# A change to a kernel

A Trainium2 kernel in Tile. Each change is traced through the code before it is run; then its result is given, and at the end why.

## The inputs

From the reference program:

~~~python
kernel_name = 'mk_conv_preact_d4_conv_nchw192_6d5073'
~~~

The reference program's inputs, by name, type and shape:

~~~text
x: float32 [2, 192, 96, 96]
L0_conv_w_reduce: float32 [180, 192]
L0_conv_b_reduce: float32 [180]
L0_conv_w_offset: float32 [360, 180]
L0_conv_b_offset: float32 [360]
L0_conv_w_dcnw: float32 [180, 180, 3, 3]
L0_conv_b_dcnw: float32 [180]
L0_conv_w_dcnh: float32 [180, 180, 3, 3]
L0_conv_b_dcnh: float32 [180]
L0_conv_w_expand: float32 [192, 180]
L0_conv_b_expand: float32 [192]
L0_conv_w_attn: float32 [2, 180]
L0_conv_b_attn: float32 [2]
L1_conv_merge_w: float32 [192, 192, 1, 1]
L1_conv_merge_b: float32 [192]
L2_conv_Wk: float32 [192, 192]
L2_conv_Wv: float32 [192, 192]
L2_conv_Wr: float32 [192, 192]
L2_conv_Wo: float32 [192, 192]
L2_conv_ln_g: float32 [192]
L2_conv_ln_b: float32 [192]
L2_conv_w_decay: float32 [192]
L2_conv_u: float32 [192]
L3_conv_W_in: float32 [768, 192]
L3_conv_conv_w: float32 [384, 1, 4]
L3_conv_conv_b: float32 [384]
L3_conv_W_x: float32 [44, 384]
L3_conv_W_dt: float32 [384, 12]
L3_conv_b_dt: float32 [384]
L3_conv_A_log: float32 [384, 16]
L3_conv_D: float32 [384]
L3_conv_W_out: float32 [192, 384]
~~~

## The kernel

This version passes the check below. Parts that the changes do not touch are left out, as marked.

~~~python
from contextlib import ExitStack
import concourse.bass as bass
from concourse import mybir
from concourse.masks import make_identity
F32 = mybir.dt.float32
I32 = mybir.dt.int32
AF = mybir.ActivationFunctionType
ALU = mybir.AluOpType
AX = mybir.AxisListType
PSUM = bass.MemoryType.PSUM
DRAM = bass.MemoryType.DRAM
B, C, H, W = 2, 192, 96, 96
HW = H * W
P = 128
CH = 96
CM, MH = 180, 90
G, CG, KK = 10, 18, 9
NS = 2 * G * KK
# ... lines 19 to 36 left out
FEW = 4
N512 = HW // 512
KCH = -(-G * KK * CG // P)
EPS = 1e-5
# ... lines 41 to 46 left out
class Net:
    def __init__(self, tc, ctx, ins):
        self.tc, self.nc, self.ins = tc, tc.nc, ins
        nc = self.nc
        self.const = ctx.enter_context(tc.tile_pool(name="const", bufs=1))
        self.dram = ctx.enter_context(tc.tile_pool(name="dram", bufs=1, space=DRAM))
        self.ident = self.const.tile([P, P], F32, name="ident")
        make_identity(nc, self.ident)
        self.eps = self.const.tile([P, 1], F32, name="eps")
        nc.vector.memset(self.eps, EPS)
# ... lines 57 to 65 left out
    def gn(self, layer, b, stats):
# ... lines 67 to 69 left out
        with tc.tile_pool(name=f"gn{layer}{b}", bufs=1) as sm, tc.tile_pool(
            name=f"gnp{layer}{b}", bufs=1, space=PSUM
        ) as ps:
# ... lines 73 to 75 left out
            pm = ps.tile([CH, 2], F32, name="pm")
            nc.tensor.matmul(pm, self.gmat, mv[:, :, 0], start=True, stop=True)
            mean = sm.tile([CH, 2], F32, name="mean")
            nc.vector.tensor_copy(mean, pm)
# ... lines 80 to 83 left out
            pv = ps.tile([CH, 2], F32, name="pv")
            nc.tensor.matmul(pv, self.gmat, d, start=True, stop=True)
            sd = sm.tile([CH, 2], F32, name="sd")
            nc.scalar.activation(sd, pv, AF.Sqrt, bias=self.eps[:CH])
# ... lines 88 to 95 left out
    def stats_of(self, src, b, stats):
        nc, tc = self.nc, self.tc
        with tc.tile_pool(name=f"st{b}", bufs=4 - 2 * b) as sb:
# ... lines 99 to 107 left out
    def layer0(self, x, out):
        nc, tc, ins = self.nc, self.tc, self.ins
        new = [self.new_stats(1, b) for b in range(B)]
        with ExitStack() as ctx:
            wp = ctx.enter_context(tc.tile_pool(name="w0", bufs=1))
# ... lines 113 to 120 left out
            far = wp.tile([1, B], I32, name="far")
            sums = [self.dram.tile([2, CM], F32, name=f"sums_d{b}") for b in range(B)]
            with tc.tile_pool(name="wn0", bufs=1) as wn:
# ... lines 124 to 127 left out
                wall, bias = self.reduce_constants(wn, xp_d, o_d)
                with tc.tile_pool(name="r0", bufs=4) as sb, tc.tile_pool(
                    name="r0p", bufs=6, space=PSUM
                ) as ps:
# ... lines 132 to 134 left out
                    for i, _ in enumerate(
                        self.reduce0(
                            x[0], gns[0], wall, bias, xp_d[0], o_d[0], sb, ps, "pr", nc.scalar
# ... lines 138 to 144 left out
                with tc.tile_pool(name="r1", bufs=2) as sb:
                    aside = (x[1], gns[1], wall, bias, xp_d[1], o_d[1], sb)
                    self.near0(0, xp_d[0], o_d[0], u_d[0], f_d[0], sums[0], far, top[0], con, aside)
                self.near0(1, xp_d[1], o_d[1], u_d[1], f_d[1], sums[1], far, top[1], con)
            for b in range(B):
                rv = nc.values_load(far[0:1, b : b + 1], min_val=0, max_val=1)
                with tc.If(rv > 0):
                    self.far0(b, xp_d[b], o_d[b], f_d[b], sums[b])
            we = ctx.enter_context(tc.tile_pool(name="we0", bufs=1))
            wex = self.load(
                "w_exp", [MH, 2, C], ins["w_exp"].rearrange("(k p) o -> p k o", k=2), we
# ... lines 156 to 161 left out
            for b in range(B):
                few = (top[b], at_d, u_d[b], xp_d[b])
                self.expand0(b, x, out, f_d[b], sums[b], few, wex, bex, wat, bat, new[b])
        return new
    def reduce_constants(self, wn, xp_d, o_d):
        nc, tc, ins = self.nc, self.tc, self.ins
        wall = wn.tile([CH, 2, CM + 2 * NS], F32, name="wall")
        bias = wn.tile([P, CM + 2 * NS], F32, name="bias")
        with tc.tile_pool(name="wr0", bufs=1) as wr, tc.tile_pool(
            name="wrp0", bufs=2, space=PSUM
        ) as ps:
# ... lines 173 to 180 left out
            nc.vector.tensor_copy(
                bias[:, :CM].rearrange("p (e q c) -> p e q c", e=2, c=CG),
# ... lines 183 to 199 left out
            for k in range(2):
                back = wr.tile([MH, 2, CH], F32, name="back")
                for m in range(2):
                    pt = ps.tile([P, 2 * NS], F32, name="pt")
# ... lines 204 to 206 left out
                    nc.vector.tensor_copy(back[:, m], pt[:MH, :CH])
                pt = ps.tile([P, 2 * NS], F32, name="pt")
                for m in range(2):
                    nc.tensor.matmul(pt[:CH], back[:, m], woff[:, m], start=m == 0, stop=m == 1)
# ... lines 211 to 213 left out
            pt = ps.tile([P, 2 * NS], F32, name="pt")
            for m in range(2):
                nc.tensor.matmul(pt, many[:, m], woff[:, m], start=m == 0, stop=m == 1)
            nc.vector.tensor_copy(bias[:, CM:], pt)
# ... lines 218 to 241 left out
        return wall, bias
    def reduce0(self, x, gn, wall, bias, xp_d, o_d, sb, ps, name, queue):
# ... lines 244 to 250 left out
        for p0 in range(0, HW, P):
# ... lines 252 to 260 left out
            for i in range(2):
                pr = ps.tile([P, 512], F32, name=name)
                for k in range(2):
                    nc.tensor.matmul(
                        pr[:, :cut],
# ... lines 266 to 270 left out
                prs.append(pr)
            yield
            pr = prs[0]
            nc.vector.tensor_tensor(xk[:, :CM], pr[:, :CM], bias[:, :CM], ALU.add)
            nc.vector.tensor_tensor(
                xk[:, CW : CW + cut - CM], pr[:, CM:cut], bias[:, CM:cut], ALU.add
            )
            nc.vector.tensor_tensor(
                xk[:, CW + cut - CM :], prs[1][:, :cut], bias[:, cut:], ALU.add
# ... lines 280 to 297 left out
        at = (first + (a - 1) * W - 1) * 2 * NS + 3 * a * c
# ... lines 299 to 303 left out
    def near_constants(self, wn, at_d):
# ... lines 305 to 307 left out
        with tc.tile_pool(name="pl0", bufs=1) as tmp:
# ... lines 309 to 319 left out
            def count(out, v, step, n):
                nc.vector.memset(out, 0.0)
                for i in range(1, n):
                    nc.vector.tensor_scalar(ge, v, float(step * i), None, ALU.is_ge)
                    nc.vector.tensor_tensor(out, out, ge, ALU.add)
            raw = self.load("b_off", [P, 2 * NS], rows_of(ins["b_off"], P), tmp)
            at = tmp.tile([P, len(TILES), 4], F32, name="at")
            inner = tmp.tile([P, 2], F32, name="inner")
            whole = tmp.tile([P, 1], F32, name="whole")
            for kind, (rows, columns) in enumerate(TILES):
                row, column = at[:, kind, 0:1], at[:, kind, 2:3]
                count(row, lane, columns, rows)
                nc.vector.scalar_tensor_tensor(
                    column, row, float(-columns), lane, ALU.mult, ALU.add
                )
                for a, (v, n) in enumerate(((row, rows), (column, columns))):
                    first = at[:, kind, 2 * a + 1 : 2 * a + 2]
                    count(whole, v, PS, n // PS)
                    nc.vector.tensor_scalar(
                        first, whole, float(PS), float(-REACH), ALU.mult, ALU.add
# ... lines 340 to 358 left out
            nc.vector.memset(corner[:, 0, nt : nt + 3], float(W - 1))
            ramp(corner[:, 1, nt : nt + 3], [[32, 3]], -1)
            ramp(corner[:, 0, nt + 3 :], [[32, 4]], -1)
            nc.vector.memset(corner[:, 1, nt + 3 :], float(W - 1))
# ... lines 363 to 374 left out
        for w in range(WS):
            nc.vector.memset(step[:, w : w + 1], float(w))
# ... lines 377 to 407 left out
        for cv in range(2):
            for c in range(0, CM, CO):
                for half in range(2):
                    lo, hi = max(c, half * MH), min(c + CO, half * MH + MH)
                    if lo < hi:
                        nc.gpsimd.dma_start(
                            out=bo[cv * CO + lo - c : cv * CO + hi - c, c // CO : c // CO + 1],
                            in_=ins["b_dcn"][lo - half * MH : hi - half * MH, cv, half : half + 1],
# ... lines 416 to 418 left out
    def near0(self, b, xp_d, o_d, u_d, f_d, sums, far, top, con, aside=None):
        nc, tc = self.nc, self.tc
        with ExitStack() as ctx:
            sb = ctx.enter_context(tc.tile_pool(name=f"n0{b}", bufs=2))
            s1 = ctx.enter_context(tc.tile_pool(name=f"n0s{b}", bufs=1))
            ss = ctx.enter_context(tc.tile_pool(name=f"n0t{b}", bufs=3))
            s4 = ctx.enter_context(tc.tile_pool(name=f"n0u{b}", bufs=3))
            sv = ctx.enter_context(tc.tile_pool(name=f"n0v{b}", bufs=3))
            sh = ctx.enter_context(tc.tile_pool(name=f"n0h{b}", bufs=3))
            pst = ctx.enter_context(tc.tile_pool(name=f"n0q{b}", bufs=5, space=PSUM))
            psf = ctx.enter_context(tc.tile_pool(name=f"n0f{b}", bufs=1, space=PSUM))
            tot = s1.tile([P, NO, STRIPS + 1], F32, name="tot")
            lst = s1.tile([P, NT, 8], F32, name="lst")
            origin = FRAME - REACH
            def positions(kind, tile, y0, x0):
# ... lines 434 to 458 left out
                away = s1.tile([P, 2, NS], F32, name="away")
                nc.scalar.activation(away, u, AF.Abs, bias=con["mid"])
                yield
                out = s1.tile([P, NS], F32, name="out")
# ... lines 463 to 468 left out
            def hats(u, l, ng):
# ... lines 470 to 481 left out
                nc.scalar.activation(hs, hs, AF.Relu, bias=con["ones"], scale=-1.0)
# ... lines 483 to 505 left out
            def turn(sp):
# ... lines 507 to 510 left out
                    pt = pst.tile([P, 512], F32, name="pt").rearrange("p (s w) -> p s w", w=LT)
# ... lines 512 to 526 left out
            def sample(sts, xw, l, kind, parts, patches):
# ... lines 528 to 538 left out
                for i in range(min(4, len(patches))):
                    j = i % together
                    if j == 0:
                        pvs = [pst.tile([P, 512], F32, name="pt") for e in range(2)]
                    for h in range(nh):
                        win, r0, c0, nr, ncol, _, _ = patches[4 * h + i]
                        w = n * nr * ncol
                        for q in range(2):
# ... lines 547 to 549 left out
                            for e in range(2):
                                nc.tensor.matmul(
# ... lines 552 to 555 left out
                                    )[:, s0 : s0 + n, r0 : r0 + nr, c0 : c0 + ncol],
# ... lines 557 to 624 left out
            def done(i, fa, ed):
                first = 8 * i - 2
                lo, hi = max(first, 0), min(first + 8, H)
                r0, n = lo - first, hi - lo
                nc.vector.tensor_tensor(
                    fa[:, :, r0 : r0 + n, W:],
                    fa[:, :, r0 : r0 + n, W:],
# ... lines 632 to 634 left out
                rows = fa[:, :, r0 : r0 + n, 2 : 2 + W]
# ... lines 636 to 651 left out
            fa = s1.tile([P, 3, 10, W + 4], F32, name="fa")
            nc.gpsimd.memset(fa, 0.0)
            ed = s1.tile([P, 3, H + 4, 4], F32, name="ed")
# ... lines 655 to 694 left out
            ctx.enter_context(
# ... lines 696 to 729 left out
            sts = {0: [turn(sps[0]), turn(sps[1])]}
# ... lines 731 to 745 left out
            for k, (n, l) in enumerate(stages):
# ... lines 747 to 761 left out
                if k + 1 < len(stages):
                    sts[k + 1] = [turn(sps[turned])]
# ... lines 764 to 767 left out
                if l == 0:
# ... lines 769 to 771 left out
                    half = parts[1] * parts[2]
                    main, more = (
                        v[:, : parts[0] * m * half].rearrange("p (h s n) -> p h s n", s=m, n=half)
# ... lines 775 to 784 left out
                if two:
                    sts[k + 1].append(turn(sps[turned]))
# ... lines 787 to 797 left out
            total = s1.tile([P, NO], F32, name="total")
            nc.vector.tensor_reduce(total, tot, AX.X, ALU.add)
            nc.vector.scalar_tensor_tensor(
                total, con["bo"], float(HW), total, ALU.mult, ALU.add
            )
            for c in range(NO):
                for cv in range(2):
                    m = min(CO, CM - c * CO)
                    nc.sync.dma_start(
                        out=sums[cv, c * CO : c * CO + m].unsqueeze(1),
                        in_=total[cv * CO : cv * CO + m, c : c + 1],
                    )
            more = s1.tile([P, 2], F32, name="more")
# ... lines 811 to 824 left out
            m1 = s1.tile([P, 1], F32, name="m1")
            nc.vector.tensor_reduce(m1, more, AX.X, ALU.max)
            pm = pst.tile([P, 512], F32, name="pt")
            nc.tensor.transpose(pm[0:1, :P], m1, self.ident)
            m2 = s1.tile([1, 1], F32, name="m2")
            nc.vector.tensor_reduce(m2, pm[0:1, :P], AX.X, ALU.max)
            nc.vector.tensor_scalar(m2, m2, 0.0, None, ALU.is_gt)
            nc.vector.tensor_copy(far[:, b : b + 1], m2)
            pm = pst.tile([P, 512], F32, name="pt")
            nc.tensor.matmul(pm[:, 0:1], con["one"], m2, start=True, stop=True)
            none = s1.tile([P, 1], F32, name="none")
            nc.vector.tensor_scalar(none, pm[:, 0:1], -1.0, 1.0, ALU.mult, ALU.add)
            nc.vector.tensor_scalar(top, top, none, None, ALU.mult)
    def far0(self, b, xp_d, o_d, f_d, sums_d):
        nc, tc, ins = self.nc, self.tc, self.ins
        S = G * KK
        with ExitStack() as ctx:
            wp = ctx.enter_context(tc.tile_pool(name=f"w0f{b}", bufs=1))
            sb = ctx.enter_context(tc.tile_pool(name=f"d0{b}", bufs=1))
            pst = ctx.enter_context(tc.tile_pool(name=f"d0t{b}", bufs=2, space=PSUM))
            psf = ctx.enter_context(tc.tile_pool(name=f"d0f{b}", bufs=2, space=PSUM))
# ... lines 846 to 862 left out
            sums = wp.tile([MH, 2, 2], F32, name="sums")
            nc.vector.memset(sums, 0.0)
# ... lines 865 to 883 left out
            with tc.For_i(0, HW // P, 1) as ti:
# ... lines 885 to 910 left out
                nc.vector.tensor_scalar(pos, pos, 0.0, float(W + 1), ALU.max, ALU.min)
# ... lines 912 to 933 left out
                nc.vector.scalar_tensor_tensor(
                    row, lo[:, 0], float(QW), lo[:, 1], ALU.mult, ALU.add
                )
                idx = sb.tile([P, NS], I32, name="idx")
                nc.vector.scalar_tensor_tensor(idx, row, float(G), groups, ALU.mult, ALU.add)
                for cv in range(2):
# ... lines 940 to 962 left out
                        pt = pst.tile([P, 4, P], F32, name="pt")
# ... lines 964 to 982 left out
                    for m in range(2):
                        nc.scalar.activation(
                            f[:, m], pf[:, m], AF.Identity, bias=bd[:, cv, m : m + 1]
# ... lines 986 to 988 left out
                    nc.vector.tensor_tensor(
                        sums[:, :, cv : cv + 1], sums[:, :, cv : cv + 1], part, ALU.add
# ... lines 991 to 995 left out
            for cv in range(2):
                nc.sync.dma_start(
                    out=sums_d[cv].rearrange("(k p) -> p k", k=2), in_=sums[:, :, cv]
                )
    def missed0(self, b, few, sm, sb):
# ... lines 1001 to 1017 left out
        def plus(x, by, y):
            out = new(x.shape[2:])
            nc.vector.scalar_tensor_tensor(out, x, float(by), y, ALU.mult, ALU.add)
# ... lines 1021 to 1041 left out
        key = top[:, :FEW]
        on = scalar(key, 0.0, ALU.is_gt)
        tile_, s = split(key, 256)
# ... lines 1045 to 1054 left out
        nc.vector.tensor_scalar(row, tile_, float(LT), lane, ALU.mult, ALU.add)
# ... lines 1056 to 1064 left out
        ipos = [whole(first), whole(scalar(first, float(NS), ALU.add))]
# ... lines 1066 to 1077 left out
        spot, weight, inside, at = None, [], [], []
        for i in range(2):
            c = scalar(low, float(i), ALU.add)
# ... lines 1081 to 1090 left out
        on = both(on, both(valid[:, :, 0], valid[:, :, 1], ALU.mult), ALU.mult)
        spot = plus(out[:, :, 0], W, out[:, :, 1])
        share = new((4,))
        got = sm.tile([P, FEW, 4, CW], F32, name="got")
        for k in range(4):
# ... lines 1096 to 1104 left out
            index = whole(
                scalar(
                    plus(at[i][:, :, 0], PITCH, at[j][:, :, 1]),
                    float(FRAME * PITCH + FRAME),
# ... lines 1109 to 1118 left out
        turn = sm.tile([P, G], F32, name="turn")
        nc.gpsimd.iota(
            turn,
# ... lines 1122 to 1127 left out
        nc.vector.tensor_tensor(
            mask,
            turn.unsqueeze(1).to_broadcast([P, FEW, G]),
# ... lines 1131 to 1154 left out
    def expand0(self, b, x, out, f_d, sums, few, wex, bex, wat, bat, new):
        nc, tc = self.nc, self.tc
        T = 512
        with tc.tile_pool(name=f"e0{b}", bufs=3) as sb, tc.tile_pool(
            name=f"e0s{b}", bufs=1
        ) as sm, tc.tile_pool(name=f"e0p{b}", bufs=4, space=PSUM) as ps, tc.tile_pool(
            name=f"e0q{b}", bufs=1, space=PSUM
        ) as pa:
# ... lines 1163 to 1165 left out
            for cv in range(2):
                nc.sync.dma_start(
                    out=total[:, :, cv], in_=sums[cv].rearrange("(k p) -> p k", k=2)
# ... lines 1169 to 1197 left out
            nc.scalar.activation(lg, lg, AF.Exp)
            nc.vector.tensor_tensor(top, lg[:, 0:1], lg[:, 1:2], ALU.add)
            nc.vector.reciprocal(top, top)
            at = sm.tile([P, 2], F32, name="at")
# ... lines 1202 to 1205 left out
            extra = sm.tile([P, FEW, C], F32, name="extra")
            for r in range(FEW):
# ... lines 1208 to 1215 left out
                for k in range(2):
                    nc.tensor.matmul(pd[:, :C], dt[:, k], wex[:, k], start=k == 0, stop=k == 1)
                nc.vector.tensor_scalar(
                    extra[:, r], pd[:, :C], share[:, r : r + 1], None, ALU.mult
                )
            line = sm.tile([P, T], F32, name="line")
# ... lines 1222 to 1228 left out
            for n in range(HW // T):
# ... lines 1230 to 1239 left out
                nc.scalar.activation(mix, ft[:, 1], AF.Copy, scale=at[:MH, 0:1])
# ... lines 1241 to 1248 left out
                nc.vector.tensor_scalar(spot, spot, float(-T), None, ALU.add)
# ... lines 1250 to 1273 left out
    def layer1(self, x, out, stats):
        nc, tc = self.nc, self.tc
        R = 16
        T = R * W
        new = [self.new_stats(2, b) for b in range(B)]
        gns = [self.gn(1, b, stats[b]) for b in range(B)]
        with tc.tile_pool(name="w1", bufs=1) as wp, tc.tile_pool(
            name="l1", bufs=2
        ) as sb, tc.tile_pool(name="l1p", bufs=4, space=PSUM) as ps:
            wm = self.load_halves("w_merge", C, wp)
# ... lines 1284 to 1313 left out
                        )
                        nc.vector.scalar_tensor_tensor(
                            t[:, k], pad[:, k, 1 : R + 1, mid], 5.0, ud, ALU.mult, ALU.subtract
                        )
                        nc.vector.tensor_tensor(t[:, k], t[:, k], lr, ALU.subtract)
                    y = sb.tile([CH, 2, T], F32, name="y")
                    tf = t.rearrange("p k y x -> p k (y x)")
                    xf = xt.rearrange("p k y x -> p k (y x)")
                    for i in range(T // 512):
                        cols = slice(i * 512, (i + 1) * 512)
                        for m in range(2):
                            pe = ps.tile([CH, 512], F32, name="pe")
                            for k in range(2):
                                nc.tensor.matmul(
                                    pe,
                                    wm[:, k, m * CH : (m + 1) * CH],
                                    tf[:, k, cols],
                                    start=k == 0,
                                    stop=k == 1,
                                )
                            nc.vector.scalar_tensor_tensor(
                                y[:, m, cols],
                                pe,
                                bm[:, m : m + 1],
                                xf[:, m, W + i * 512 : W + (i + 1) * 512],
                                ALU.add,
                                ALU.add,
                            )
                            nc.vector.bn_stats(
                                new[b][:, m, r // R * (T // 512) + i, :], y[:, m, cols]
                            )
                    nc.scalar.dma_start(
                        out=halves(out[b])[:, :, r * W : r * W + T], in_=y
                    )
        return new
    def layer2(self, x, out, stats):
        nc, tc, ins = self.nc, self.tc, self.ins
        T = 512
        NC = HW // T
        HP = P // 2
        FAR = 60.0
        new = [self.new_stats(3, b) for b in range(B)]
        gns = [self.gn(2, b, stats[b]) for b in range(B)]
        with ExitStack() as ctx:
            wp = ctx.enter_context(tc.tile_pool(name="w2", bufs=1))
            sb = ctx.enter_context(tc.tile_pool(name="l2", bufs=2))
# ... lines 1360 to 1369 stand in the diff
                src = ins[name]
                nc.sync.dma_start(out=t[:CH, 0:1], in_=src[:, 0:1])
                nc.sync.dma_start(out=t[CH:, 0:1], in_=src[: P - CH, 1:2])
                for e in range(2):
                    nc.sync.dma_start(out=t[e * HP : (e + 1) * HP, 1:2], in_=src[P - CH :, 1:2])
                return t
            u, ew, ln_g, ln_b = (packed(n) for n in ("u", "w_decay", "ln_g", "ln_b"))
            nc.scalar.activation(ew, ew, AF.Exp)
            w = wp.tile([P, 2], F32, name="w")
            nc.vector.tensor_scalar(w, ew, -1.0, None, ALU.mult)
            nu = wp.tile([P, 2], F32, name="nu")
            nc.vector.tensor_scalar(nu, u, -1.0, None, ALU.mult)
            less = wp.tile([P, P], F32, name="less")
            nc.vector.memset(less, -1.0 / C)
            center = wp.tile([P, P], F32, name="center")
            nc.vector.tensor_tensor(center, self.ident, less, ALU.add)
            mean = wp.tile([P, 3, 2], F32, name="mean")
            nc.vector.memset(mean, 0.0)
            turn = wp.tile([2, 3, P], F32, name="turn")
            for g in range(2):
                nc.vector.memset(mean[:, g, g : g + 1], 1.0 / C)
                nc.vector.memset(mean[g * HP : (g + 1) * HP, 2, g : g + 1], 1.0 / C)
            for g in range(3):
                pt = pm.tile([P, T], F32, name="pm")
                nc.tensor.transpose(pt[:2, :P], mean[:, g], self.ident)
                nc.vector.tensor_scalar(turn[:, g], pt[:2, :P], -0.5 * C, None, ALU.mult)
            def parts(g):
                if g < 2:
                    return [(slice(0, P), g)]
                return [(slice(e * HP, (e + 1) * HP), e) for e in range(2)]
            def centered(put, h):
                for g in range(3):
                    pt = pm.tile([P, T], F32, name="pm")
                    n = h(g)[0].shape[-1]
                    for to, b in parts(g):
                        src = [(slice(0, P), b), (slice(b * HP, (b + 1) * HP), 2)]
                        for i, (at, k) in enumerate(src):
                            same = k == g
                            nc.tensor.matmul(
                                pt[to, :n],
                                (center if same else less)[at, to],
                                h(k)[0][at],
                                start=i == 0,
                                stop=i == 1,
                                tile_position=(at.start, to.start),
                            )
                    put(g, pt[:, :n])
            raw = wp.tile([P, 2, C], F32, name="raw")
            nc.sync.dma_start(out=raw[:, 0], in_=ins["w_o"][:P])
            for e in range(2):
                nc.sync.dma_start(out=raw[e * HP : (e + 1) * HP, 1], in_=ins["w_o"][P:])
            bo = wp.tile([CH, 2], F32, name="bo")
            for m in range(2):
                pt = pm.tile([P, T], F32, name="pm")
                cols = slice(m * CH, (m + 1) * CH)
                nc.tensor.matmul(pt[:CH, 0:1], raw[:, 0, cols], ln_b[:, 0:1], start=True, stop=False)
                nc.tensor.matmul(
                    pt[:CH, 0:1], raw[:HP, 1, cols], ln_b[:HP, 1:2], start=False, stop=True
                )
                nc.vector.tensor_copy(bo[:, m : m + 1], pt[:CH, 0:1])
            for k in range(2):
                nc.vector.tensor_scalar(raw[:, k], raw[:, k], ln_g[:, k : k + 1], None, ALU.mult)
            wo = wp.tile([P, 2, C], F32, name="wo")
            def weights(g, pt):
                if g != 1:
                    nc.vector.tensor_copy(wo[:, g // 2], pt)
            centered(weights, lambda g: (raw[:, g // 2],))
            half_d = self.dram.tile([3, NC, P, 3, T], F32, name="half_d")
            weights_of = {}
            for n in "kvr":
                for b in range(B):
                    t = wp.tile([CH, 2, C], F32, name=f"w{n}{b}")
                    for k in range(2):
                        nc.vector.tensor_scalar(
                            t[:, k], plain[n][:, k], gns[b][0][:, k : k + 1], None, ALU.mult
                        )
                    weights_of[n, b] = t
            def project(pe, g, weight, rhs):
                for to, b in parts(g):
                    cols = slice(0, P) if g < 2 else slice(P, C)
# ... lines 1450 to 1458 left out
            bias = {}
            for n in "vr":
                bias[n] = wp.tile([P, 3], F32, name=f"bias{n}")
                for g in range(3):
                    pt = pm.tile([P, T], F32, name="pm")
# ... lines 1464 to 1469 left out
                    if n == "v":
                        nc.vector.tensor_copy(bias[n][:, g : g + 1], pt[:, 0:1])
                    else:
                        nc.vector.tensor_scalar(
                            bias[n][:, g : g + 1], pt[:, 0:1], FAR, None, ALU.add
                        )
            far = wp.tile([P, 1], F32, name="far")
            nc.vector.memset(far, FAR)
            ctx.enter_context(
                tc.manual_schedule(
                    engines={
                        mybir.EngineType.PE,
                        mybir.EngineType.Activation,
                        mybir.EngineType.DVE,
                        mybir.EngineType.Pool,
                    }
                )
            )
            tc.keep_in_program_order(
                nc.scalar.preload_act_table_set("natural_log_exp_and_others")
            )
            seq = [(False, c, g) for c in range(NC) for g in range(3)]
            seq += [(True, c, g) for c in reversed(range(NC)) for g in range(3)]
            got = [{} for _ in seq]
            xts = {}
            chunks = {}
            last = {}
            def load(i):
                back, c, g = seq[i]
                if g == 0:
                    xts[back, c] = []
                    for b in range(B):
                        xt = sb.tile([CH, 2, T], F32, name=f"xt{b}")
                        nc.sync.dma_start(out=xt, in_=halves(x[b])[:, :, c * T : (c + 1) * T])
                        xts[back, c].append(xt)
            def load_half(i):
                back, c, g = seq[i]
                if back:
                    t = s4.tile([P, 3, T], F32, name="hv")
                    nc.sync.dma_start(out=t, in_=half_d[g, c])
                    got[i]["half"] = t
                    got[i]["v"] = t[:, 2]
            def key(i):
                back, c, g = seq[i]
                k = pk.tile([P, T], F32, name="k")
                project(k, g, lambda b: weights_of["k", b], lambda b, j: xts[back, c][b][:, j])
                got[i]["k"] = k
            def value(i):
                back, c, g = seq[i]
                pe = pv.tile([P, T], F32, name="v")
                project(pe, g, lambda b: weights_of["v", b], lambda b, j: xts[back, c][b][:, j])
                hv = s4.tile([P, 3, T], F32, name="hv")
                nc.scalar.activation(hv[:, 2], pe, AF.Identity, bias=bias["v"][:, g : g + 1])
                got[i].update(hv=hv, v=hv[:, 2])
            def gate(i):
# ... lines 1525 to 1534 stand in the diff
                return (slice(1, T + 1), slice(0, T)) if seq[i][0] else (slice(0, T), slice(1, T + 1))
            def carry(i):
                back, c, g = seq[i]
                opq = sb.tile([P, 3, T + 1], F32, name=f"opq{g}")
                first, end = (T, 0) if back else (0, T)
                if (back, g) in last:
                    nc.scalar.copy(opq[:, :, first], last[back, g][:, :, end])
                else:
                    nc.gpsimd.memset(opq[:, 0, first : first + 1], -1e38)
                    nc.gpsimd.memset(opq[:, 1:, first], 0.0)
                last[back, g] = opq
                got[i].update(opq=opq, first=first)
            def top(i):
                g = seq[i][2] // 2
                was, now = spans(i)
                opq, first, k = (got[i][n] for n in ("opq", "first", "k"))
                nc.vector.tensor_tensor_scan(
                    along(i, opq[:, 0, now]),
                    w[:, g : g + 1].to_broadcast([P, T]),
                    along(i, k),
                    opq[:, 0, first : first + 1],
                    ALU.add,
                    ALU.max,
                )
                z = sb.tile([P, T], F32, name="z")
                nc.vector.tensor_tensor(z, k, opq[:, 0, was], ALU.subtract)
                got[i]["z"] = z
            def weight(i, name, pool, tile, scale, bias):
                g = seq[i][2] // 2
                t = sb.tile([P, T], F32, name="t")
                nc.scalar.activation(t, got[i]["z"], AF.Relu, bias=bias[:, g : g + 1], scale=scale)
                e = pool.tile([P, T], F32, name=tile)
                nc.scalar.activation(e, t, AF.Exp, scale=-1.0)
                got[i][name] = e
            def weighted(i):
                if seq[i][0]:
                    weight(i, "b", sb, "b2", -1.0, w)
                    weight(i, "a", pa, "e", 1.0, ew)
                else:
                    weight(i, "b", sb, "b2", -1.0, w)
                    weight(i, "a", pm, "pm", 1.0, ew)
                weight(i, "eb", sb, "eb", -1.0, nu)
                weight(i, "ea", pa, "e", 1.0, u)
            def times_v(i):
                bv = sb.tile([P, T], F32, name="bv")
                nc.gpsimd.tensor_tensor(bv, got[i]["b"], got[i]["v"], ALU.mult)
                got[i]["bv"] = bv
            def sums(i):
                was, now = spans(i)
                opq, first, a = (got[i][n] for n in ("opq", "first", "a"))
                for j, add in ((2, got[i]["b"]), (1, got[i]["bv"])):
                    nc.vector.tensor_tensor_scan(
                        along(i, opq[:, j, now]),
                        along(i, a),
                        along(i, add),
                        opq[:, j, first : first + 1],
                        ALU.mult,
                        ALU.add,
                    )
                if seq[i][0]:
                    nd = s3.tile([P, 2, T], F32, name="nd")
                else:
                    nd = got[i]["hv"]
                got[i]["nd"] = nd
                for j, s in ((1, 2), (0, 1)):
                    nc.vector.tensor_tensor(nd[:, j], got[i]["ea"], opq[:, s, was], ALU.mult)
            def own(i):
                eb, v = got[i]["eb"], got[i]["v"]
                ev = sb.tile([P, T], F32, name="ev")
                nc.gpsimd.tensor_tensor(ev, eb, v, ALU.mult)
                got[i]["ev"] = ev
            def ended(i):
                nd = got[i]["nd"]
                nc.gpsimd.tensor_tensor(nd[:, 1], nd[:, 1], got[i]["eb"], ALU.add)
                nc.gpsimd.tensor_tensor(nd[:, 0], nd[:, 0], got[i]["ev"], ALU.add)
                back, c, g = seq[i]
                if not back:
                    nc.sync.dma_start(out=half_d[g, c], in_=nd)
# ... lines 1613 to 1638 stand in the diff
                nc.vector.scalar_tensor_tensor(
                    chunks[c][:, g], nd[:, 0], -0.5, r0, ALU.mult, ALU.mult
                )
            def tail(c):
                h = chunks[c]
                yos = []
                for b in range(B):
                    yo = s1.tile([CH, 2, T], F32, name=f"yo{b}")
                    nc.sync.dma_start(out=yo, in_=halves(x[b])[:, :, c * T : (c + 1) * T])
                    yos.append(yo)
                yield
                sq = s1.tile([P, 3, T], F32, name="sq")
                centered(
                    lambda g, pt: nc.scalar.activation(sq[:, g], pt, AF.Square),
                    lambda g: (h[:, g],),
                )
                yield
                yield
                pt = pm.tile([P, T], F32, name="pm")
                for g in range(3):
                    nc.tensor.matmul(pt[:2], mean[:, g], sq[:, g], start=g == 0, stop=g == 2)
                r0 = s1.tile([2, T], F32, name="rs0")
                nc.scalar.activation(r0, pt[:2], AF.Ln, bias=self.eps[:2])
                nc.scalar.activation(r0, r0, AF.Exp, scale=-0.5)
# ... lines 1663 to 1672 stand in the diff
                    nc.tensor.matmul(pt, turn[:, g], rs, start=True, stop=True)
                    nc.vector.tensor_tensor(h[:, g], h[:, g], pt, ALU.mult)
                yield
                for m in range(2):
                    yield
                    cols = slice(m * CH, (m + 1) * CH)
                    pts = [pm.tile([P, T], F32, name="pm") for _ in range(B)]
                    for b in range(B):
                        nc.tensor.matmul(pts[b][:CH], wo[:, 0, cols], h[:, b], start=True, stop=False)
                    for b in range(B):
                        at = slice(b * HP, (b + 1) * HP)
                        nc.tensor.matmul(
                            pts[b][:CH],
                            wo[at, 1, cols],
                            h[at, 2],
                            start=False,
                            stop=True,
                            tile_position=(at.start, 0),
                        )
                    for b in range(B):
                        yo = yos[b]
                        nc.vector.scalar_tensor_tensor(
                            yo[:, m],
                            pts[b][:CH],
                            bo[:, m : m + 1],
                            yo[:, m],
                            ALU.add,
                            ALU.add,
                        )
                        nc.vector.bn_stats(new[b][:, m, c, :], yo[:, m])
                        if m == 1:
                            nc.sync.dma_start(
                                out=halves(out[b])[:, :, c * T : (c + 1) * T], in_=yo
                            )
                    yield
            n = len(seq)
            def at(f, i):
                if 0 <= i < n:
                    f(i)
            def back(i):
# ... lines 1713 to 1755 stand in the diff
                    tails = tails[-1:] + [tail(seq[i - 2][1])]
            for t in tails:
                for _ in t:
                    pass
        return new
    def layer3(self, x, out, stats):
        nc, tc, ins = self.nc, self.tc, self.ins
        T = 512
        NC = HW // T
        NBC = 2 * NST
        NV = 4
        NQ = ND * NV
        gns = [self.gn(3, b, stats[b]) for b in range(B)]
        with ExitStack() as ctx:
            wp = ctx.enter_context(tc.tile_pool(name="w3", bufs=1))
            s1 = ctx.enter_context(tc.tile_pool(name="l3s", bufs=1))
            sb = ctx.enter_context(tc.tile_pool(name="l3", bufs=2))
            s3 = ctx.enter_context(tc.tile_pool(name="l3h", bufs=3))
            sc = ctx.enter_context(tc.tile_pool(name="l3c", bufs=4))
            dr = ctx.enter_context(tc.tile_pool(name="l3d", bufs=2, space=DRAM))
            w_in = self.load_halves("w_in", 2 * DI, wp)
            cw = self.load("conv_w", [P, ND, 4], pool=wp)
            cb = self.load("conv_b", [P, ND], pool=wp)
            wx = wp.tile([P, ND, NBC + DTR], F32, name="wx")
            src = ins["w_x"].rearrange("(d p) o -> p d o", p=P)
            nc.sync.dma_start(out=wx[:, :, :NST], in_=src[:, :, DTR + NST :])
            nc.sync.dma_start(out=wx[:, :, NST:NBC], in_=src[:, :, DTR : DTR + NST])
            nc.sync.dma_start(out=wx[:, :, NBC:], in_=src[:, :, :DTR])
            wdt = wp.tile([NBC + DTR, DI], F32, name="wdt")
            nc.vector.memset(wdt, 0.0)
            nc.sync.dma_start(out=wdt[NBC:], in_=ins["w_dt"])
            pick = wp.tile([NST, NST, 8], F32, name="pick")
            nc.vector.tensor_copy(
                pick, self.ident[:NST, :NST].unsqueeze(2).to_broadcast([NST, NST, 8])
            )
            b2 = self.load("b_dt", [P, ND], pool=wp)
            nc.vector.tensor_tensor(b2, b2, b2, ALU.add)
            alog = self.load("A_log", [P, ND, NST], pool=wp)
            dsk = self.load("D", [P, ND], pool=wp)
            w_out = self.load("w_out", [P, ND, C], ins["w_out"].rearrange("(d p) o -> p d o", p=P), wp)
            same = wp.tile([P, 32], F32, name="same")
            nc.vector.tensor_reduce(
                same, self.ident.rearrange("p (r m) -> p m r", r=4), axis=AX.X, op=ALU.add
            )
            spread = wp.tile([P, NV, NST, 8], F32, name="spread")
            for v in range(NV):
# ... lines 1802 to 1819 left out
            with tc.tile_pool(name="l3z", bufs=1, space=PSUM) as pz:
# ... lines 1821 to 1843 left out
            nc.scalar.activation(nA, nA, AF.Exp)
            nc.vector.tensor_scalar(nA, nA, -1.0, None, ALU.mult)
            ps = ctx.enter_context(tc.tile_pool(name="l3p", bufs=1, space=PSUM))
            pa = ctx.enter_context(tc.tile_pool(name="l3a", bufs=5, space=PSUM))
# ... lines 1848 to 1857 left out
            ctx.enter_context(
# ... lines 1859 to 1872 left out
            def early(s):
# ... lines 1874 to 1876 left out
                xn = s1.tile([CH, 2, T], F32, name="xn")
                gs, gb = gns[b]
                for k in range(2):
                    nc.scalar.activation(
                        xn[:, k], xt[:, k], AF.Identity, bias=gb[:, k : k + 1], scale=gs[:, k : k + 1]
# ... lines 1882 to 1884 left out
                xi = s1.tile([P, ND, T + 3], F32, name="xi")
# ... lines 1886 to 1909 left out
                for d in range(ND):
# ... lines 1911 to 1916 left out
                    nc.scalar.activation(us[:, d], pe, AF.Identity, bias=cb[:, d : d + 1])
# ... lines 1918 to 1921 left out
            def late(s):
# ... lines 1923 to 1943 left out
                du = s1.tile([P, ND, T], F32, name="du")
                ud = dr.tile([ND, NV, 8, 4, T], F32, name="ud")
                got[s].update(xd=xd, cs=rows[0], bs=rows[1], dl=dl, ud=ud)
                ln = s1.tile([P, ND, T], F32, name="ln")
                yield
                for d in range(ND):
# ... lines 1950 to 1954 left out
                    nc.scalar.activation(du[:, d], pe, AF.Abs, bias=b2[:, d : d + 1])
                    nc.scalar.activation(dl[:, d], pe, AF.Relu, bias=b2[:, d : d + 1])
                    yield
                nc.scalar.activation(du, du, AF.Exp, scale=-1.0)
                nc.scalar.activation(ln, du, AF.Identity, bias=1.0)
                yield
                nc.vector.scalar_tensor_tensor(du, ln, -1.0, du, ALU.add, ALU.subtract)
                nc.scalar.activation(ln, ln, AF.Ln)
# ... lines 1963 to 2004 left out
            def decay(k):
                s, q, _, _ = where(k)
                for r in range(4):
                    da = got[s]["da", q][r]
                    nc.scalar.activation(
                        da, da, AF.Exp, scale=nA[:, 4 * q + r : 4 * q + r + 1]
# ... lines 2011 to 2067 left out
            def gate(k):
                s, q, i, v = where(k)
                if i == 0:
                    got[s]["y"] = s1.tile([P, ND, T], F32, name="y")
# ... lines 2072 to 2074 left out
            def output(s):
                b, c = steps[s]
                y = got[s]["y"]
                xr = s1.tile([CH, 2, T], F32, name="xr")
# ... lines 2079 to 2172 left out
def network(tc, ins, out):
    with ExitStack() as ctx:
        net = Net(tc, ctx, ins)
        x = ins["x"]
        xs = [net.dram.tile([B, C, HW], F32, name=f"x{i}_d") for i in range(1, 4)]
# ... lines 2178 to 2181 left out
def arrays_of(inputs):
    import numpy as np
    a = {k: np.asarray(v) for k, v in inputs.items()}
    l0, l1, l2, l3 = ({k[8:]: v for k, v in a.items() if k.startswith(f"L{i}_conv_")} for i in range(4))
# ... lines 2186 to 2190 left out
    got = {
        "x": a["x"].reshape(B, C, HW),
# ... lines 2193 to 2233 left out
def kernel(**inputs):
# ... lines 2235 to 2244 left out
    out = nc.dram_tensor("out_0", (B, C, HW), mybir.dt.from_np(np.dtype("float32")), kind="ExternalOutput").ap()
# ... lines 2246 to 2248 left out
    return r.results[0]["out_0"].reshape(B, C, H, W)
~~~

## The check

Each version is built for the chip and then run in the instruction-level simulator with its race detector on. The run must end, and the outputs must be finite and agree with the reference within bounds. A version can fail by a data race, a semaphore race, a deadlock, NaN or inf, wrong values, a read of memory that it has not written, or a refusal by the build. The simulator fills memory that was never written with NaN and refuses most reads of bytes that still belong to an earlier tile. Tile gives a tile its slot at its first write; tiles of one tag take their slots in the order in which the code first writes them, while other ready work may be reordered; a deadlock over slots is found when the kernel is built.

## Change 1, to the kernel above

~~~diff
--- before.py
+++ after.py
@@ -1360,10 +1360,11 @@
             s3 = ctx.enter_context(tc.tile_pool(name="l2s", bufs=3))
             s4 = ctx.enter_context(tc.tile_pool(name="l2t", bufs=4))
             s1 = ctx.enter_context(tc.tile_pool(name="l2o", bufs=1))
-            pk = ctx.enter_context(tc.tile_pool(name="l2k", bufs=2, space=PSUM))
-            pv = ctx.enter_context(tc.tile_pool(name="l2v", bufs=1, space=PSUM))
+            pk = ctx.enter_context(tc.tile_pool(name="l2k", bufs=1, space=PSUM))
+            pv = ctx.enter_context(tc.tile_pool(name="l2v", bufs=2, space=PSUM))
             pa = ctx.enter_context(tc.tile_pool(name="l2a", bufs=2, space=PSUM))
-            pm = ctx.enter_context(tc.tile_pool(name="l2m", bufs=3, space=PSUM))
+            pr = ctx.enter_context(tc.tile_pool(name="l2r", bufs=1, space=PSUM))
+            pm = ctx.enter_context(tc.tile_pool(name="l2m", bufs=2, space=PSUM))
             plain = {n: self.load_halves(f"w_{n}", C, wp) for n in "kvr"}
             def packed(name):
                 t = wp.tile([P, 2], F32, name=f"p_{name}")
@@ -1525,10 +1526,9 @@
                 back, c, g = seq[i]
                 pe = pv.tile([P, T], F32, name="v")
                 project(pe, g, lambda b: weights_of["r", b], lambda b, j: xts[back, c][b][:, j])
-                er = sb.tile([P, T], F32, name="er")
-                nc.scalar.activation(er, pe, AF.Relu, bias=bias["r"][:, g : g + 1])
-                nc.scalar.activation(er, er, AF.Exp, bias=far, scale=-1.0)
-                got[i]["er"] = er
+                nc.scalar.activation(pe, pe, AF.Relu, bias=bias["r"][:, g : g + 1])
+                nc.scalar.activation(pe, pe, AF.Exp, bias=far, scale=-1.0)
+                got[i]["er"] = pe
             def along(i, ap):
                 return ap[:, ::-1] if seq[i][0] else ap
             def spans(i):
@@ -1613,26 +1613,24 @@
             def crossed(i):
                 nd, half = got[i]["nd"], got[i]["half"]
                 nc.gpsimd.tensor_tensor(half[:, 0], half[:, 0], nd[:, 1], ALU.mult)
+                nc.gpsimd.tensor_tensor(nd[:, 1], nd[:, 1], half[:, 1], ALU.mult)
             def joined(i):
                 nd, half = got[i]["nd"], got[i]["half"]
-                nc.vector.tensor_tensor(nd[:, 0], nd[:, 0], half[:, 1], ALU.mult)
-                nc.vector.tensor_tensor(nd[:, 1], nd[:, 1], half[:, 1], ALU.mult)
                 nc.vector.scalar_tensor_tensor(
                     nd[:, 1], got[i]["er"], 1.0, nd[:, 1], ALU.add, ALU.mult
                 )
+                nc.vector.tensor_tensor(nd[:, 0], nd[:, 0], half[:, 1], ALU.mult)
                 nc.gpsimd.tensor_tensor(nd[:, 0], nd[:, 0], half[:, 0], ALU.add)
-                r0 = sb.tile([P, T], F32, name="r0")
+                r0 = pr.tile([P, T], F32, name="r0")
                 nc.scalar.activation(r0, nd[:, 1], AF.Ln)
                 nc.scalar.activation(r0, r0, AF.Exp, scale=-1.0)
                 got[i]["r0"] = r0
-            def inverse(i):
-                nd = got[i]["nd"]
-                nc.gpsimd.tensor_tensor(nd[:, 1], nd[:, 1], got[i]["r0"], ALU.mult)
             def scaled(i):
                 back, c, g = seq[i]
                 nd, r0 = got[i]["nd"], got[i]["r0"]
                 if g == 0:
                     chunks[c] = s3.tile([P, 3, T], F32, name="h")
+                nc.vector.tensor_tensor(nd[:, 1], nd[:, 1], r0, ALU.mult)
                 nc.vector.scalar_tensor_tensor(
                     r0, nd[:, 1], -2.0, r0, ALU.add, ALU.mult
                 )
@@ -1663,10 +1661,10 @@
                 yield
                 yield
                 rs = s1.tile([2, T], F32, name="rs")
-                nc.vector.scalar_tensor_tensor(rs, pt[:2], EPS, r0, ALU.add, ALU.mult)
-                nc.gpsimd.tensor_tensor(rs, rs, r0, ALU.mult)
+                nc.vector.scalar_tensor_tensor(pt[:2], pt[:2], EPS, r0, ALU.add, ALU.mult)
+                nc.vector.tensor_tensor(pt[:2], pt[:2], r0, ALU.mult)
+                nc.vector.scalar_tensor_tensor(rs, pt[:2], -3.0, r0, ALU.add, ALU.mult)
                 yield
-                nc.vector.scalar_tensor_tensor(rs, rs, -3.0, r0, ALU.add, ALU.mult)
                 yield
                 for g in range(3):
                     pt = pm.tile([P, T], F32, name="pm")
@@ -1713,43 +1711,42 @@
                 return 0 <= i < n and seq[i][0]
             for i in range(6):
                 at(load, i)
-            for i in range(3):
-                key(i)
             for i in range(2):
                 carry(i)
+                key(i)
                 value(i)
                 top(i)
+            key(2)
+            carry(2)
             weighted(0)
             times_v(0)
             tails = []
             for i in range(n + 9):
                 at(load, i + 6)
                 at(load_half, i + 2)
-                at(key, i + 3)
-                at(carry, i + 2)
                 for t in tails:
                     next(t, None)
                 if back(i - 1):
                     crossed(i - 1)
-                if back(i - 2):
-                    inverse(i - 2)
                 if i < n:
                     own(i)
                 at(weighted, i + 1)
                 at(times_v, i + 1)
+                if i < n:
+                    sums(i)
+                at(carry, i + 3)
                 if i + 2 < n and not back(i + 2):
                     value(i + 2)
                 if back(i + 1):
                     gate(i + 1)
-                if i < n:
-                    sums(i)
+                if back(i - 2):
+                    scaled(i - 2)
                 at(top, i + 2)
+                at(key, i + 3)
                 if i < n:
                     ended(i)
                 if back(i - 1):
                     joined(i - 1)
-                if back(i - 2):
-                    scaled(i - 2)
                 for t in tails:
                     next(t, None)
                 if back(i - 2) and seq[i - 2][2] == 2:
~~~

### Trace

1. The hunks in diff order:
- Pools: `pk` 2→1, `pv` 1→2, `pa` stays 2, new `pr` 1, `pm` 3→2 (PSUM).
- `gate`: `er` stays in the `pv` tile, with both activations in place.
- `crossed`/`joined`/`inverse`/`scaled`: the nd[:,1]*half[:,1] product moves to Pool, `r0` moves to PSUM, `inverse` is removed and its product runs on DVE in `scaled`.
- `tail`: the Newton step works in place on `pt[:2]`, and `rs` is written by one final DVE instruction.
- Main loop: `key`, `carry`, `scaled` and `sums` are reordered.

2. PSUM space. A [P, 512] fp32 tile is one 2 KiB bank. Before: 2+1+2+3 = 8. After: 1+2+2+1+2 = 8. This fits the 8 banks per partition.

3. Operand legality. Does Pool touch PSUM now? `crossed` reads `nd` and `half`, both SBUF. `joined` on Pool adds nd[:,0] and half[:,0], both SBUF. The only Pool reader of `r0` was `inverse`, which is gone. The old Pool product on `rs` is now a DVE instruction.

The Trainium skill's PSUM page allows a VectorE instruction one PSUM tensor input. `joined` has `er` (PSUM) with nd (SBUF); `scaled` has nd with `r0`; the tail has `pt[:2]` with the SBUF `r0`. One each, and all writes are fp32. Legal.

4. Arithmetic. `crossed` forms half0*nd1 first and then nd1*half1, both on Pool in order; `joined` then forms (er+1)*nd1. The values are as before. `scaled`: nd1*r0, then (nd1-2)*r0, then nd0*(-0.5)*r0, the same formula. Tail: ((pt+EPS)*r0*r0-3)*r0, the same.

5. `pk` with one slot. Prologue: key(0), top(0), key(1), top(1), key(2). Trip 0: top(2), then key(3). Each k is read only in its `top` (the scan and the `z` subtract), before the next key. Closed by `at(top, i + 2)` standing above `at(key, i + 3)`.

6. `carry`. Trip i calls carry(i+3) after sums(i), so `last[back, g]` is entry i, with stream 0 filled by top(i) two trips earlier and streams 1 and 2 by sums(i). carry(0), (1), (2) come from the prologue and use the memsets. At the turn, (True, g) is not yet in `last`, so the memsets run again. `opq{g}` has two slots: entry i+3 displaces entry i-3, which is finished. Closed.

7. `pv` with two slots. In trip i gate(i+1) needs the slot of gate(i-1), whose last reader is joined(i-1), later in the same trip. Can PE and DVE lock each other here? DVE work ahead of joined(i-1) is sums(i), scaled(i-2) and top(i+2). top(i+2) needs key(i+2), issued in trip i-1; sums(i) needs the weights of trip i-1 and bv(i). None needs PE after gate(i+1). crossed(i-1) is ahead of own(i) on Pool.

A load on SP may also wait: for i-1 divisible by 3, load(i+5) waits for gate(i+1) to finish reading the old chunk. joined(i-1)'s first DVE instruction does not need it. The chain unwinds.

8. `pr` with one slot. In trip i scaled(i-2), the last reader of r0(i-2), precedes joined(i-1), which writes r0(i-1). Closed by the moved `scaled` call.

9. `pm` with two slots, forward half. `weighted` writes a(i+1) while a(i) is live until sums(i). Two tiles, and a(i-1) is already free. ACT waits at most on earlier DVE work. Closed.

10. `pm`, tails. The yields number 12: 1 after the `yo` loads, 2 and 3 after `centered`, 4 and 5 after the `pt` matmuls and r0, 6 and 7 after `rs`, 8 after the turn loop, 9/10 for m=0, 11/12 for m=1. So call 2 writes three short `pm` tiles, call 4 writes the variance `pt`, call 6 reads it last, call 8 writes three short tiles, and calls 10 and 12 each write `pts[0]` and `pts[1]`.

A tail gets two calls a trip and a new tail starts every three trips, so the older tail A is six calls ahead of the newer B. With A created in trip t and B in t+3:
- t+4: A7, B1, A8, B2.
- t+5: A9, B3, A10, B4.
- t+6: A11, B5, A12, B6.
The list `tails[-1:] + [tail(...)]` runs A first.

11. Is there room at A12? B4 has written its `pt` into one `pm` slot, and its readers are in B6, after A12 in the code:
`nc.vector.scalar_tensor_tensor(pt[:2], pt[:2], EPS, r0, ALU.add, ALU.mult)` and the two lines after it. A12 runs `pts = [pm.tile([P, T], F32, name="pm") for _ in range(B)]` and first writes both by `start=True` matmuls before either is closed by its `start=False` matmul.

pts[0] takes the other slot once A10's tiles are evacuated. pts[1] then needs a third slot. Only two exist: one holds B's `pt`, the other A's pts[0].

12. Can either slot come free? pts[0] is freed by A12's DVE `scalar_tensor_tensor` into `yo[:, m]`. That needs pts[0]'s second matmul, which stands behind pts[1]'s first matmul on PE. B's `pt` is freed by B6 on DVE, which stands behind A12's evacuations on DVE.

So PE waits for DVE's B6, DVE waits at A12's evacuation of pts[0], and that waits for PE. This is a cycle provided PE and DVE keep code order. The printed `tc.manual_schedule(engines={PE, Activation, DVE, Pool})` encloses this loop and names both engines; its name is read as fixing their order. With three slots the before version had exactly enough: pt, pts[0], pts[1].

13. Does it occur in every run? NC = 9216/512 = 18 chunks, so A and B overlap from the second backward chunk on. `mean`/`turn` set-up tiles in `pm` are finished by then, and backward `a` uses `pa`. No other `pm` tile is involved, so nothing timing-dependent avoids it.

14. Weighing. Space, operand types, values, `pk`, `pv`, `pr` and the carry order hold. The two-slot `pm` pool cannot hold the newer tail's variance sum and the older tail's output pair together, and their release is ordered behind the blocked write. The forecast is a slot deadlock found at the build; the one reservation is that the manual schedule might permit reordering on PE or DVE.

Verdict before the run: it deadlocks (chance of passing: 7 in 100).

### Result

The version deadlocked.

~~~text
DeadlockException: Deadlock detected!
Tile yo0_86267 (needed by I-86268, InstDMACopy from kernel.py::1645) is waiting for a slot of tag 'yo0' (without tag= or offset=, a tile's tag is its name) of pool 'l2o' (bufs=1); all of that tag's slots are held by yo0_86069.
Tile yo1_86269 (needed by I-86270, InstDMACopy from kernel.py::1645) is waiting for a slot of tag 'yo1' (without tag= or offset=, a tile's tag is its name) of pool 'l2o' (bufs=1); all of that tag's slots are held by yo1_86071.
Tile hv_86582 (needed by I-86583, InstDMACopy from kernel.py::1510) is waiting for a slot of tag 'hv' (without tag= or offset=, a tile's tag is its name) of pool 'l2t' (bufs=4); all of that tag's slots are held by hv_86265, hv_86353, hv_86423, hv_86494.
Tile pm_86479 (needed by I-86481, InstMatmult from kernel.py::1679) is waiting for a slot of tag 'pm' (without tag= or offset=, a tile's tag is its name) of pool 'l2m' (bufs=2); all of that tag's slots are held by pm_86416, pm_86478.
Tile xt0_86578 (needed by I-86579, InstDMACopy from kernel.py::1504) is waiting for a slot of tag 'xt0' (without tag= or offset=, a tile's tag is its name) of pool 'l2' (bufs=2); all of that tag's slots are held by xt0_86142, xt0_86349.
Tile xt1_86580 (needed by I-86581, InstDMACopy from kernel.py::1504) is waiting for a slot of tag 'xt1' (without tag= or offset=, a tile's tag is its name) of pool 'l2' (bufs=2); all of that tag's slots are held by xt1_86144, xt1_86351.
Tile e_86510 (needed by I-86511, InstActivation from kernel.py::1567) is waiting for a slot of tag 'e' (without tag= or offset=, a tile's tag is its name) of pool 'l2a' (bufs=2); all of that tag's slots are held by e_86435, e_86443.
If the tiles on a line above must be live at the same time, raise bufs= for their tag or give some of them another tag.
  line 2243, in kernel: with tile.TileContext(nc) as tc:
~~~

## Trying a fix

Steps 11 and 12 found it: `pm_86479`, first written by the matmul at line 1679, lacks a slot while `pm_86416` (newer variance sum) and `pm_86478` (older `pts[0]`) hold both. The newer sum must be released before call A12; call B5 is printed ahead of it.

~~~diff
--- before.py
+++ after.py
@@ -1660,9 +1660,9 @@
                 nc.scalar.activation(r0, r0, AF.Exp, scale=-0.5)
                 yield
-                yield
                 rs = s1.tile([2, T], F32, name="rs")
                 nc.vector.scalar_tensor_tensor(pt[:2], pt[:2], EPS, r0, ALU.add, ALU.mult)
                 nc.vector.tensor_tensor(pt[:2], pt[:2], r0, ALU.mult)
                 nc.vector.scalar_tensor_tensor(rs, pt[:2], -3.0, r0, ALU.add, ALU.mult)
+                yield
                 yield
                 yield
~~~

The three DVE lines on `pt[:2]` move from B6 to B5, so A12 finds both `pm` slots releasable by earlier work. B4 still follows A10, and all later calls keep their numbers. B5 waits only for matmuls and activations of B4, so it adds no cycle. Pool sizes stay at 8 banks and the arithmetic is unchanged. A slot fault in the reordered main loop, hidden by the first deadlock, is the remaining risk; recounting found none. Chance of passing: 87 in 100.

The patched version passed the check.

The run confirms that the move closes the deadlock and bears out the recounted loop; the patched version was not run on a chip. The patch cures the fault and gives up one call of slack before the refinement. Copying `pt[:2]` to SBUF in call 4, with the refinement reading the copy, should also free the slot in time; it was not run. "B5 waits only for matmuls and activations of B4" is false: `rs`, with one slot, also waits for A8's matmuls, which stand earlier.

## Why change 1 failed

Tile gives a tile its slot at its first write, and a slot returns only after the last use of the tile that holds it. Where all of a tag's slots are held, the last use of at least one of the tiles that hold them must not depend on the write that waits for a slot, be it through data or through the order that an engine keeps. Standing later in the code is not enough for a deadlock: in step 7 `joined(i-1)` stands after `gate(i+1)`, but nothing that it needs waits for that write. The message gives the slots and the code gives the order. Before the change, `bufs=3` on `l2m` protected these lines, with room for one `pt` and two `pts`.

On a chip. The build stops while the instructions are being ordered, so no program exists and nothing reaches a chip.

The trace in hindsight. The forecast was right. Steps 10 to 12 decided it: the 12 yields, the six-call lead and the three tiles for two slots hold when recounted. Step 11 places the readers of `pt` in B6 and passes over one, the `AF.Ln` activation in call 4; the last reader is still in B6, so the conclusion stands. Step 12 rested on a reading, that `tc.manual_schedule` fixes the order on PE and DVE; the deadlock agrees with it, and so does the pass after a move of one yield. The patched version keeps the pools, the operand placement, the arithmetic and the loop order of steps 2 to 9, so these held together in a complete run.

To carry over. When a change takes a slot from a tag, count the tiles that are live at each first write, with those of every overlapping generator. Where no slot is free, check whether the last use that would free one depends on the blocked write, through data or through the order that an engine keeps.
